# Plain and causal attention blocks with soft-tree feed-forward, eight sequences

A Trainium2 kernel in raw Bass, and a series of changes to it. Each change is traced through the code, then its result is given.

Sixteen phases of 64 slots each run attention over one sequence, first as a plain block and later, on that block's output, as a causal rotary block. In each slot PE computes one raw score unit `LEAD` slots ahead for the row maximum and one shifted key-major score tile, ACT exponentiates the tile, and DVE reduces maxima and, once per group, divides. The negated maxima are transposed into `shift_rows` and copied by DMA into row `SHIFT_ROW` of `q_stack`, so that the key-major matmul already contains the shift. Tables of slots place the finishing work of the previous phase and the preparation of the next one between these core steps. Every queue follows the same slot order, and named semaphores with per-engine counts order producers and consumers.

## The inputs

The reference program's inputs, by name, type and shape:

~~~text
L0_attn_a_x: float32 [8, 512, 256]
L0_attn_a_qkv_w: float32 [768, 256]
L0_attn_a_qkv_b: float32 [768]
L0_attn_a_out_w: float32 [256, 256]
L0_attn_a_out_b: float32 [256]
L0_attn_b_Wq: float32 [256, 256]
L0_attn_b_Wk: float32 [256, 256]
L0_attn_b_Wv: float32 [256, 256]
L0_attn_b_Wo: float32 [256, 256]
L0_ffn_Wq: float32 [256, 256]
L0_ffn_routers: float32 [255, 256]
L0_ffn_leaf_keys: float32 [256, 256]
L0_ffn_leaf_values: float32 [256, 256]
L0_ffn_Wout_w: float32 [256, 256]
L0_ffn_Wout_b: float32 [256]
~~~

## The kernel

This version passes the check below. Parts that the changes do not touch are left out, as marked.

~~~python
from contextlib import ExitStack
import numpy as np
import concourse.bass as bass
from concourse import mybir
F32 = mybir.dt.float32
BF16 = mybir.dt.bfloat16
ALU = mybir.AluOpType
ACT = mybir.ActivationFunctionType
AX_X = mybir.AxisListType.X
P = 128
BATCH, T, D = 8, 512, 256
HEADS = 16
DH = D // HEADS
PAIRS = DH // 2
TILES = T // P
KC = D // P
LEVELS = 8
LEAVES = 2 ** LEVELS
NODES = LEAVES - 1
EPS = 1e-5
THETA = 10000.0
SCALE = float(DH) ** -0.5
MASKED = -1e30
DMA = 16
GROUP = 4
GROUPS = HEADS // GROUP
COLS = 32
BLOCKS = P // COLS
VALUE = DH + 1
QUERY_PARTS = (0, 0, 0, 1, 1, 2)
KEY_PARTS = (0, 1, 2, 0, 1, 0)
SPLITS = len(QUERY_PARTS)
SPLIT_ROWS = SPLITS * DH
SHIFT_ROW = SPLIT_ROWS
STACK_ROWS = SPLIT_ROWS + 1
STEPS = GROUPS * TILES
SLOTS = STEPS * GROUP
GROUP_SLOTS = SLOTS // GROUPS
LEAD = 24
SHIFT_LAG = 2
MIX_LAG = 8
OUT_LAG = MIX_LAG + 1
TURN_LAG = MIX_LAG + 5
RING = 4
SCORE_BANKS = 3
PHASES = 2 * BATCH
AHEAD = 3
FINISH = (
    ("bias_input", 0, (), 1), ("bias_input", 1, (), 3),
    ("turn_attended", 0, (13,), 14), ("turn_attended", 1, (14,), 15),
    ("project_out", 0, (18, 19), 20), ("moments", 0, (), 21),
    ("project_out", 1, (21, 22), 23), ("moments", 1, (), 23), ("spread", 0, (), 24),
    ("normalize", 0, (), 27), ("normalize", 1, (), 28),
    ("turn_normed", 0, (30,), 31), ("turn_normed", 1, (31,), 32),
    ("gates", 0, (35, 37), 38), ("gates", 1, (38, 39), 40),
    ("leaves", 0, (), 42), ("leaves", 1, (), 43), ("leaves", 2, (), 44), ("leaves", 3, (), 45), ("leaves", 4, (), 46),
# ... lines 57 to 59 left out
PREPARE = (
# ... lines 61 to 63 left out
    ("heads_k", 0, (1, 2), 3), ("heads_k", 1, (3, 5), 6), ("heads_q", 0, (6, 7), 8), ("heads_q", 1, (10, 11), 12),
    ("values", 0, (26, 27), 28), ("values", 1, (43, 45), 46),
)
PREPARE_PLAIN = PREPARE + (
    ("high_k", 0, (), 3), ("rest_k", 0, (), 4), ("middle_k", 0, (), 5), ("low_k", 0, (), 6),
    ("high_k", 1, (), 6), ("rest_k", 1, (), 7), ("middle_k", 1, (), 8), ("low_k", 1, (), 9),
    ("high_q", 0, (), 8), ("rest_q", 0, (), 10), ("middle_q", 0, (), 11), ("low_q", 0, (), 12),
    ("high_q", 1, (), 12), ("rest_q", 1, (), 13), ("middle_q", 1, (), 14), ("low_q", 1, (), 15),
)
PREPARE_CAUSAL = PREPARE + (
    ("products_k", 0, (), 4), ("products_k", 1, (), 4), ("products_k", 2, (), 7), ("products_k", 3, (), 7),
    ("rotate_k", 0, (), 10), ("rotate_k", 1, (), 11), ("high_k", 0, (), 11), ("high_k", 1, (), 12),
    ("products_q", 0, (), 12), ("products_q", 1, (), 12), ("products_q", 2, (), 14), ("products_q", 3, (), 14),
    ("rest_k", 0, (), 12), ("rest_k", 1, (), 13), ("middle_k", 0, (), 13), ("middle_k", 1, (), 14),
    ("low_k", 0, (), 16), ("low_k", 1, (), 16), ("rotate_q", 0, (), 18), ("rotate_q", 1, (), 19),
    ("high_q", 0, (), 19), ("high_q", 1, (), 20), ("rest_q", 0, (), 20), ("rest_q", 1, (), 21),
    ("middle_q", 0, (), 21), ("middle_q", 1, (), 22), ("low_q", 0, (), 22), ("low_q", 1, (), 23),
)
PREPARE_FIRST = (
    ("moments", 0), ("spread", 0), ("normalize", 0), ("moments", 1), ("spread", 1), ("normalize", 1),
    ("turn_normed", 0), ("turn_normed", 1), ("heads_k", 0), ("heads_k", 1), ("high_k", 0), ("heads_q", 0),
    ("high_k", 1), ("heads_q", 1), ("rest_k", 0), ("rest_k", 1), ("middle_k", 0), ("high_q", 0), ("middle_k", 1),
    ("high_q", 1), ("low_k", 0), ("low_k", 1), ("rest_q", 0), ("rest_q", 1), ("middle_q", 0), ("middle_q", 1),
    ("low_q", 0), ("low_q", 1), ("values", 0), ("values", 1),
)
FINISH_LAST = (
    ("turn_attended", 0), ("turn_attended", 1), ("project_out", 0), ("moments", 0), ("spread", 0),
    ("project_out", 1), ("normalize", 0), ("moments", 1), ("spread", 1), ("normalize", 1), ("turn_normed", 0),
    ("gates", 0), ("turn_normed", 1), ("gates", 1),
    ("leaves", 0), ("leaves", 1), ("leaves", 2), ("leaves", 3), ("leaves", 4),
    ("leaves", 5), ("leaves", 6), ("leaves", 7), ("leaves", 8), ("leaves", 9),
    ("turn_leaves", 0), ("mix", 0), ("turn_leaves", 1), ("mix", 1),
)
LEAF_LEVELS = ((0, 1, 2, 3), (4, 5), (6,), (7,), (7,))
BANK_STEPS = ("turn_attended", "project_out", "turn_normed", "gates", "turn_leaves", "mix", "heads_k", "heads_q",
              "values")
PLAIN_DMAS, CAUSAL_DMAS = 2 * SPLITS, 4 * SPLITS
EVENTS = (
# ... lines 102 to 105 left out
    "rotated", "high", "rest", "middle", "low", "values_full", "values_ready", "stacked0", "stacked1",
    "x_loaded", "x_again", "moved", "kept", "stored",
)
def causal(n):
    return n >= PHASES - AHEAD or (n >= AHEAD and n % 2 == AHEAD % 2)
def element(n):
    if n >= PHASES - AHEAD:
        return n - PHASES + BATCH
    return n if n < AHEAD else (n - AHEAD) // 2 + (0 if causal(n) else AHEAD)
def alone(n):
    return n < 0 or n >= PHASES
def tiles(i, n):
    return range(2 * i, 2 * i + 2) if alone(n) else range(TILES)
def ready_late(m):
    return m in (1, AHEAD, PHASES - 1)
def work_of(n):
    if n > 0:
        yield from ((slots, slot, step, i, n - 1) for step, i, slots, slot in FINISH)
    for m in range(max(n + 1, 1), min(n + 3, PHASES)):
        for step, i, slots, slot in PREPARE_CAUSAL if causal(m) else PREPARE_PLAIN:
            slots, slot = [(max(at, 0) if ready_late(m) else at) + SLOTS * (m - 1 - n) for at in slots], \
                (max(slot, 0) if ready_late(m) else slot) + SLOTS * (m - 1 - n)
            if 0 <= slot < SLOTS:
                yield slots, slot, step, i, m
def schedule(n):
    due = {}
    for _, slot, step, i, m in sorted(work_of(n), key=lambda w: w[1]):
        due.setdefault(slot, []).append((step, i, m))
    return due
def matmul_schedule(n):
    due = {}
    for slots, _, step, i, m in sorted(work_of(n), key=lambda w: w[1]):
        for part, slot in enumerate(slots):
            due.setdefault(slot, []).append((step, i, m, part))
    return due
def score_unit(n, slot):
    n, unit = n + (slot + LEAD) // SLOTS, (slot + LEAD) % SLOTS
    return n, unit, unit // 16, unit % 16 // TILES, unit % TILES
def score_bank(n, unit):
    return (unit + n % 2) % SCORE_BANKS
def units_since(n, unit):
    before = [(p, u) for p in (n - 1, n) for u in range(SLOTS) if (p, u) < (n, unit)]
    return next(i for i, (p, u) in enumerate(reversed(before)) if score_bank(p, u) == score_bank(n, unit))
def shift_due(n, unit):
    return unit % 16 == SHIFT_LAG and 16 < n * SLOTS + unit < PHASES * SLOTS + 16
def out_due(n, slot):
    if slot % GROUP_SLOTS == (GROUP_SLOTS - GROUP + TURN_LAG) % GROUP_SLOTS and (n > 0 or slot >= TURN_LAG):
        return (slot // GROUP_SLOTS - (1 if TURN_LAG >= GROUP else 0)) % GROUPS
    return None
# ... lines 155 to 165 left out
class Count:
    def __init__(self):
        self.n = dict.fromkeys(EVENTS, 0)
        self.last_read = {}
    def add(self, event, times=1):
        self.n[event] += times
    def some(self, event, back=0):
        return self.n[event] > back
    def of(self, event, back=0):
        return self.n[event] - back
    def next(self, event):
        self.add(event)
        return self.of(event)
def build(nc, x, w, out):
    with ExitStack() as ctx:
        def sb(name, shape, dt=F32):
            return ctx.enter_context(nc.sbuf_tensor(name, shape, dt))
        def bank(name, shape):
            return ctx.enter_context(nc.psum_tensor(name, shape, F32))
        def sem(name):
            return ctx.enter_context(nc.semaphore(name))
# ... lines 187 to 205 left out
        def values_of(s):
            return v_flat[s][:, 0:TILES * HEADS * VALUE].rearrange("p (t h d) -> p t h d", t=TILES, h=HEADS)
# ... lines 208 to 221 left out
        def tiles_of(i):
            return scratch[:, i, :].rearrange("p (t n) -> p t n", t=TILES)
        def halves_of(i):
            return scratch[:, i, :].rearrange("p (c n) -> p c n", c=2)
        def staged(i, n):
            room = (x_kept, x_causal)[i // 2][:, 2 * (i % 2):2 * (i % 2) + 2, :].rearrange("p t n -> p (t n)")
            return room[:, 0:KC * n].rearrange("p (k n) -> p k n", k=KC)
# ... lines 229 to 232 left out
        def rest_of(which, m):
            return halves_of(1) if which == "q" and not causal(m) else halves_of(4)
# ... lines 235 to 239 left out
        def by_tile(bank):
            return bank[:, :].rearrange("p (t n) -> p t n", t=2)
        def by_head(bank):
            return bank[:, :].rearrange("p (q j c) -> p q j c", q=TILES, j=GROUP)
# ... lines 244 to 254 left out
        FIRST = ("a_k", "a_q", "a_v", "a_k_bias", "a_q_bias", "a_v_bias")
        FOLD = ("ffn_q", "routers", "leaf_values", "ffn_o", "ffn_bias")
        REST = ("a_o", "b_q", "b_k", "b_v", "b_o", "a_o_bias", "cosine", "sine")
        block = ctx.enter_context(nc.Block())
        def load_weight(eng, name, loaded):
# ... lines 260 to 270 left out
            else:
                at = FOLD.index(name)
                dst, src = staged(at, w[name].shape[1]), by_rows(w[name])
            eng.dma_start(dst, src).then_inc(loaded, DMA)
        def program(core, steps, opening, closing):
            def phase(n):
                due = schedule(n)
                for slot in range(SLOTS):
                    core(n, slot)
                    for step, i, m in due.get(slot, ()):
                        if step in steps:
                            steps[step](m, i, n, bank_of.get((step, i, m, n)))
            for step, i in PREPARE_FIRST:
                if step in steps:
                    steps[step](0, i, -1, bank_of.get((step, i, 0, -1)))
            opening()
            for n in range(PHASES):
                phase(n)
            closing()
            for step, i in FINISH_LAST:
                if step in steps:
                    steps[step](PHASES - 1, i, PHASES, bank_of.get((step, i, PHASES - 1, PHASES)))
        def stream(m, n):
            if n >= m:
                return x_causal if causal(m) else x_plain
            return x_in if not causal(m) else x_moved if m < PHASES - 1 else x_plain
        def kept(m):
            return x_kept if m < PHASES - 2 else x_moved if m < PHASES - 1 else x_plain
        @block.sync
        def _(sp):
            count = Count()
            def one(tensor, e):
                return tensor[e].rearrange("(t p) d -> p t d", p=P)
            def load_x(m):
                if count.some("normed"):
                    sp.wait_ge(on["normed"], count.of("normed"))
                    sp.nop(nofuse=True)
                sp.dma_start(x_in[:, :, :], one(x, element(m))).then_inc(on["x_loaded"], DMA)
            def load_again(m):
                if count.some("x_ready"):
                    sp.wait_ge(on["x_ready"], count.of("x_ready"))
                    sp.nop(nofuse=True)
                sp.dma_start(x_again[:, :, :], one(x, element(m))).then_inc(on["x_again"], DMA)
            def core(n, slot):
                if slot == 0:
                    if n > 0:
                        count.add("keyed_full", SLOTS)
                    else:
                        load_x(1)
                if slot == 10 and n + 2 < PHASES and not causal(n + 2):
                    load_x(n + 2)
                if slot == 40 and not causal(n):
                    load_again(n)
            def stack(m, which, part):
                dst = (q_stack if which == "q" else k_stack)[m % 2]
                held = on["stacked0"] if m % 2 == 0 else on["stacked1"]
                for r, holds in enumerate(QUERY_PARTS if which == "q" else KEY_PARTS):
                    if holds == part and causal(m):
                        for c in range(2):
                            rows = slice(r + SPLITS * PAIRS * c, r + SPLITS * PAIRS * (c + 1), SPLITS)
                            sp.dma_start(dst[rows, :, :], parts[which][part][:, c, :]).then_inc(held, DMA)
                    elif holds == part:
                        sp.dma_start(dst[r:SPLIT_ROWS:SPLITS, :, :], parts[which][part][:, :, :]).then_inc(held, DMA)
            def stack_high(which):
# ... lines 335 to 345 left out
            def stack_middle(which):
                def step(m, i, n, bank):
                    count.add("middle")
                    if i == 1:
                        sp.wait_ge(on["middle"], count.of("middle"))
                        sp.nop(nofuse=True)
                        stack(m, which, 1)
                return step
            def stack_low(which):
                def step(m, i, n, bank):
                    count.add("low")
                    if i == 1:
                        sp.wait_ge(on["low"], count.of("low"))
                        sp.nop(nofuse=True)
                        stack(m, which, 2)
                return step
            def normalize(m, i, n, bank):
                count.add("normed")
            def move():
# ... lines 365 to 368 left out
                if count.some("kept"):
                    sp.wait_ge(on["kept"], count.of("kept") * DMA)
                    sp.nop(nofuse=True)
                sp.dma_start(x_moved[:, :, :], x_plain[:, :, :]).then_inc(on["moved"], DMA)
                count.add("moved")
            def keep():
                sp.wait_ge(on["x_ready"], count.of("x_ready"))
                sp.nop(nofuse=True)
                sp.wait_ge(on["moved"], count.of("moved") * DMA)
                sp.nop(nofuse=True)
                sp.dma_start(x_kept[:, :, :], x_moved[:, :, :]).then_inc(on["kept"], DMA)
                count.add("kept")
            def project_out(m, i, n, bank):
                count.add("x_ready")
                if i == 1 and causal(m) and n < PHASES - AHEAD:
                    keep()
                    move()
            def mix(m, i, n, bank):
                count.add("x_ready")
                if i == 1 and m == 1:
                    keep()
                if i == 1 and m < 2:
                    move()
                if causal(m) and (i == 1 or alone(n)):
                    sp.wait_ge(on["x_ready"], count.of("x_ready"))
                    sp.nop(nofuse=True)
                    some = tiles(i, n)
                    sp.dma_start(one(out, element(m))[:, some[0]:some[-1] + 1, :],
                                 x_causal[:, some[0]:some[-1] + 1, :]).then_inc(on["stored"], DMA)
                    count.add("stored")
            def opening():
                pass
            def closing():
                pass
            sp.sem_inc(on["stored"], DMA)
            count.add("stored")
            load_x(0)
            for name in FIRST:
                load_weight(sp, name, first_loaded)
            for name in FOLD:
                load_weight(sp, name, fold_loaded)
            for name in REST:
                load_weight(sp, name, rest_loaded)
            program(core, dict(high_k=stack_high("k"), middle_k=stack_middle("k"),
                                          low_k=stack_low("k"), high_q=stack_high("q"),
                                          middle_q=stack_middle("q"), low_q=stack_low("q"),
                                          normalize=normalize, project_out=project_out, mix=mix),
                    opening, closing)
            sp.wait_ge(on["stored"], count.of("stored") * DMA)
        @block.gpsimd
        def _(pool):
# ... lines 420 to 423 left out
            for t in neg_max:
                pool.memset(t[:, :], 0.0).then_inc(constants, 1)
            for s in range(2):
                pool.memset(v_flat[s][:, TILES * HEADS * VALUE:], 0.0).then_inc(zeroed, 1)
                pool.memset(values_of(s)[:, :, :, DH:VALUE], 1.0).then_inc(constants, 1)
            pool.wait_ge(zeroed, 5)
            pool.affine_select(out=ident[:, :], in_=ident[:, :], compare_op=ALU.not_equal, fill=1.0, base=0,
                               pattern=[[-1, P]], channel_multiplier=1).then_inc(constants, 1)
            pool.affine_select(out=mask_b[:, T - P:], in_=mask_b[:, T - P:], compare_op=ALU.is_ge, fill=MASKED, base=0,
                               pattern=[[-1, P]], channel_multiplier=1).then_inc(constants, 1)
            ones = parts["k"][2][0:HEADS, 0, :]
            pool.memset(ones, 1.0).then_inc(ones_made, 1)
            pool.wait_ge(ones_made, 1)
            for s in range(2):
                pool.dma_start(k_stack[s][SHIFT_ROW:STACK_ROWS, :, :], ones).then_inc(ones_set, DMA)
            def send_shift(n, slot):
                n, unit, g, _, _ = score_unit(n, slot)
                if not shift_due(n, unit):
                    return
                n, g = (n, g - 1) if g else (n - 1, GROUPS - 1)
                pool.wait_ge(on["shift_row"], count.next("shift_row"))
                pool.nop(nofuse=True)
                sent = on["shift_sent0"] if g % 2 == 0 else on["shift_sent1"]
                row = q_stack[n % 2][SHIFT_ROW:STACK_ROWS, GROUP * g:GROUP * (g + 1), :]
                row = row.rearrange("o j (t b q) -> o (j t) b q", t=TILES, b=BLOCKS)
                for b in range(BLOCKS):
                    pool.dma_start(row[:, :, b, :], shift_rows[g % 2][COLS * b:COLS * b + GROUP * TILES, :])\
                      .then_inc(sent, DMA)
            def core(n, slot):
                send_shift(n, slot)
                step, r = slot // 4, slot % 4
                if r == 3:
                    count.add("exp_done", GROUP)
                    if causal(n):
                        kb = step % TILES
                        tile = probs[step % RING][:, :, P * kb:P * kb + P]
                        pool.wait_ge(on["exp_done"], count.of("exp_done"))
                        pool.nop(nofuse=True)
                        pool.affine_select(out=tile, in_=tile, compare_op=ALU.is_ge, fill=0.0, base=0,
                                           pattern=[[0, GROUP], [1, P]], channel_multiplier=-1)\
                            .then_inc(on["causal_done"], 1)
            def add_bias(dst, i, bias):
                two = dst[:, 2 * i:2 * i + 2, :]
                row = wide_bias[bias][:, :].unsqueeze(1).broadcast_to([P, 2, D])
                pool.tensor_tensor(two, two, row, ALU.add).then_inc(on["biased"], 1)
            def bias_input(m, i, n, bank):
                if not causal(m):
                    if i == 0:
                        pool.wait_ge(on["x_again"], count.next("x_again") * DMA)
                        pool.nop(nofuse=True)
                    add_bias(x_again, i, "a_o_bias")
            def spread_step(m, i, n, bank):
                pool.wait_ge(on["variance"], count.next("variance"))
                pool.nop(nofuse=True)
                some = slice(tiles(i, n)[0], tiles(i, n)[-1] + 1)
                pool.tensor_tensor(rstd[:, some], variance[:, some], minus_half[:, some], ALU.pow)\
                    .then_inc(on["rstd"], 1)
            def normalize(m, i, n, bank):
                count.add("normed")
            def products(which):
                def step(m, i, n, bank):
# ... lines 485 to 487 left out
                    if i % 2 == 0:
                        pool.wait_ge(on["raw_ready"], count.next("raw_ready"))
                        pool.nop(nofuse=True)
                    if i == 0 and count.some("rotated"):
# ... lines 492 to 497 left out
            def heads(m, i, n, bank):
                if not causal(m):
                    count.add("raw_ready")
            def rotate(m, i, n, bank):
                if causal(m):
                    count.add("rotated")
            def low_part(which):
                def step(m, i, n, bank):
                    if m == 0 and which == "k" and i == 0:
                        pool.wait_ge(ones_set, 2 * DMA)
                    pool.wait_ge(on["middle"], count.next("middle"))
                    pool.nop(nofuse=True)
                    pool.tensor_tensor(parts[which][2][:, i, :], rest_of(which, m)[:, i, :], parts[which][1][:, i, :],
                                       ALU.subtract).then_inc(on["low"], 1)
                return step
            def opening():
                pool.wait_ge(rest_loaded, DMA * len(REST))
                for slot in range(-LEAD, 0):
                    send_shift(0, slot)
            def closing():
                pass
            program(core, dict(bias_input=bias_input, spread=spread_step, normalize=normalize,
                                            heads_k=heads, heads_q=heads,
                                            products_k=products("k"), products_q=products("q"),
                                            rotate_k=rotate, rotate_q=rotate, low_k=low_part("k"),
                                            low_q=low_part("q")), opening, closing)
        @block.scalar
        def _(act):
            count = Count()
            act.wait_ge(first_loaded, DMA * len(FIRST))
            def core(n, slot):
                step, j = slot // GROUP, slot % GROUP
                kb = step % TILES
                q0 = P * kb if causal(n) else 0
                if j == 0:
                    if count.some("mixed_done", RING - 1):
                        act.wait_ge(on["mixed_done"], count.of("mixed_done", RING - 1))
                    count.add("mixed_done")
                act.wait_ge(on["keyed_full"], count.next("keyed_full"))
                act.activation(probs[step % RING][:, j, q0:T], ps_key[slot % 2][:, 0:T - q0], ACT.Exp,
                               scale=SCALE).then_inc(on["exp_done"], 1)
                ended = (GROUP_SLOTS - GROUP + OUT_LAG) % GROUP_SLOTS
                if slot % GROUP_SLOTS == ended and (n > 0 or slot >= GROUP_SLOTS):
                    copy_out((slot // GROUP_SLOTS - 1) % GROUPS, OUT_LAG // GROUP)
            def copy_out(g, begun):
                act.wait_ge(on["mixed_done"], count.of("mixed_done", begun))
                act.activation(out_raw[g % 2][:, :], ps_out[:, :], ACT.Copy).then_inc(on["out_ready"], 1)
            def opening():
                pass
            def closing():
                copy_out(GROUPS - 1, 0)
            def turn(m, i, n, bank):
                act.wait_ge(on["turned_full"], count.next("turned_full"))
                dst = turned_heads if n < m else turned_block
                act.activation(dst[:, :, 2 * P * i:2 * P * i + 2 * P],
                               bank[:, :].rearrange("p (k n) -> p k n", k=KC), ACT.Copy).then_inc(on["turned"], 1)
            def gates(m, i, n, bank):
                act.wait_ge(on["gates_full"], count.next("gates_full"))
                act.activation(tanh_gates[:, 2 * i:2 * i + 2, 0:NODES], by_tile(bank)[:, :, 0:NODES], ACT.Tanh,
                               scale=0.5).then_inc(on["gates"], 1)
            def heads(which):
                def step(m, i, n, bank):
                    act.wait_ge(on["heads_full"], count.next("heads_full"))
                    dst = raw[which][:, i, :]
                    if causal(m):
# ... lines 563 to 568 left out
            def high_part(which):
                def step(m, i, n, bank):
                    if causal(m):
                        act.wait_ge(on["rotated"], count.next("rotated"))
                    else:
                        act.wait_ge(on["raw_ready"], count.of("raw_ready"))
                    act.activation(parts[which][0][:, i, :], raw[which][:, i, :], ACT.Copy).then_inc(on["high"], 1)
                return step
            def middle_part(which):
                def step(m, i, n, bank):
                    act.wait_ge(on["rest"], count.next("rest"))
                    act.activation(parts[which][1][:, i, :], rest_of(which, m)[:, i, :], ACT.Copy)\
                       .then_inc(on["middle"], 1)
                return step
            def values(m, i, n, bank):
                count.add("values_full")
                if causal(m):
                    act.wait_ge(on["values_full"], count.of("values_full"))
                    act.activation(values_of(m % 2)[:, 2 * i:2 * i + 2, :, 0:DH],
                                   by_tile(bank).rearrange("p t (h d) -> p t h d", h=HEADS), ACT.Copy)\
                       .then_inc(on["values_ready"], 1)
# ... lines 590 to 594 left out
        def _(dve):
            count = Count()
            def largest(n, slot):
                n, unit, g, j, qt = score_unit(n, slot)
                if n < PHASES:
                    keys = P * (qt + 1) if causal(n) else T
                    dve.wait_ge(on["scores_full"], count.next("scores_full"))
                    src, dst = ps_max[score_bank(n, unit)][:, 0:keys], neg_max[g % 2][:, TILES * j + qt:TILES * j + qt + 1]
                    if causal(n):
# ... lines 604 to 610 left out
                if shift_due(n, unit):
                    h = (g + 1) % 2
                    sent = on["shift_sent0"] if h == 0 else on["shift_sent1"]
                    dve.wait_ge(on["max_done"], count.of("max_done", SHIFT_LAG + 1 if n < PHASES else 0))
                    if count.some(f"shift_sent{h}"):
                        dve.wait_ge(sent, count.of(f"shift_sent{h}") * DMA)
                    count.add(f"shift_sent{h}", BLOCKS)
                    dve.transpose(shift_rows[h][:, :], neg_max[h][:, :]).then_inc(on["shift_row"], 1)
            def divide(g, bank):
                turned = by_head(bank)
                if count.some("attended"):
                    dve.wait_ge(on["attended"], count.of("attended"))
                count.add("attended")
                dve.wait_ge(on["out_turned"], count.next("out_turned"))
                dve.reciprocal(inverse[:, :, :], turned[:, :, :, DH]).then_inc(on["inverse_done"], 1)
                dve.wait_ge(on["inverse_done"], count.next("inverse_done"))
                dst = attended[:, :, GROUP * DH * g:GROUP * DH * (g + 1)].rearrange("p q (j d) -> p q j d", j=GROUP)
                dve.tensor_tensor(dst, turned[:, :, :, 0:DH],
                                  inverse[:, :, :].unsqueeze(3).broadcast_to([P, TILES, GROUP, DH]), ALU.mult)\
                   .then_inc(on["attended"], 1)
            def core(n, slot):
                largest(n, slot)
                if out_due(n, slot) is not None:
                    divide(out_due(n, slot), bank_of["turn_out", n, slot])
            def opening():
                dve.wait_ge(constants, 6)
                dve.wait_ge(fold_loaded, DMA * len(FOLD))
                dve.wait_ge(fold_full, 1)
                for c in range(KC):
                    dve.tensor_copy(gate_w[:, c, 0:NODES], ps_max[c][:, 0:NODES]).then_inc(folded, 1)
                    dve.tensor_tensor(leaf_w[:, c, :], ps_key[c][:, 0:D], attended[:, 0, :], ALU.add)\
                       .then_inc(leaf_sum, 1)
                dve.wait_ge(leaf_sum, KC)
                dve.tensor_scalar(leaf_w[:, :, :], leaf_w[:, :, :], 2.0 ** -LEVELS, None, ALU.mult).then_inc(folded, 1)
                for slot in range(-LEAD, 0):
                    largest(0, slot)
            def closing():
                divide(GROUPS - 1, bank_of["turn_out", PHASES, 0])
            def add(m, i, bank, src):
                two = slice(2 * i, 2 * i + 2)
                dst = x_causal if causal(m) else x_plain
                dve.wait_ge(on["added_full"], count.next("added_full"))
                dve.tensor_tensor(dst[:, two, :], by_tile(bank), src[:, two, :], ALU.add).then_inc(on["x_ready"], 1)
                count.add("x_ready")
            def project_out(m, i, n, bank):
                if i == 0 and causal(m):
                    dve.wait_ge(on["kept"], count.of("kept") * DMA)
                    dve.wait_ge(on["stored"], count.next("stored") * DMA)
                elif not causal(m):
                    dve.wait_ge(on["biased"], count.next("biased"))
                    if i == 0 and count.some("moved"):
                        dve.wait_ge(on["moved"], count.of("moved") * DMA)
                add(m, i, bank, kept(m) if causal(m) else x_again)
                if i == 1 and causal(m) and n < PHASES - AHEAD:
                    count.add("kept")
                    count.add("moved")
            def mix(m, i, n, bank):
                add(m, i, bank, stream(m, n))
                if i == 1 and m < 2:
                    count.add("moved")
                    count.add("kept", m)
            def moments_step(m, i, n, bank):
                src = stream(m, n)
                if src is x_in and i == 0:
                    dve.wait_ge(on["x_loaded"], count.next("x_loaded") * DMA)
                elif src is x_moved and i == 0:
                    dve.wait_ge(on["moved"], count.of("moved") * DMA)
                elif n >= m or m == PHASES - 1:
                    dve.wait_ge(on["x_ready"], count.of("x_ready"))
                for t in (2 * i, 2 * i + 1):
                    last = dve.bn_stats(moments[:, t, :], src[:, t, :])
                last.then_inc(on["moments_done"], 1)
                count.add("moments_done")
            def spread_step(m, i, n, bank):
                dve.wait_ge(on["moments_done"], count.of("moments_done"))
                dve.nop(nofuse=True)
                some = tiles(i, n)
                for t in some:
                    last = dve.bn_aggr(spread[:, t, :], moments[:, t, :])
                last.then_inc(on["spread_done"], 1)
                dve.wait_ge(on["spread_done"], count.next("spread_done"))
                some = slice(some[0], some[-1] + 1)
                dve.tensor_scalar(variance[:, some], spread[:, some, 1], EPS, None, ALU.add)\
                   .then_inc(on["variance"], 1)
            def normalize(m, i, n, bank):
                src = stream(m, n)
                if i == 0 or alone(n):
                    dve.wait_ge(on["rstd"], count.next("rstd"))
                if i == 0:
                    if n < m and count.some("low"):
# ... lines 701 to 747 left out
            def rest_part(which):
                def step(m, i, n, bank):
                    dve.wait_ge(on["high"], count.next("high"))
                    if which == "q" and causal(m):
                        dve.wait_ge(on["low"], count.of("low"))
                    dve.tensor_tensor(rest_of(which, m)[:, i, :], raw[which][:, i, :], parts[which][0][:, i, :],
                                      ALU.subtract).then_inc(on["rest"], 1)
                    count.add("rest")
                return step
            def low_step(m, i, n, bank):
                count.add("low")
            def values(m, i, n, bank):
                dst = values_of(m % 2)[:, 2 * i:2 * i + 2, :, 0:DH]
                src = by_tile(bank).rearrange("p t (h d) -> p t h d", h=HEADS)
# ... lines 762 to 775 left out
        def _(pe):
            count = Count()
            def take(bank, event):
                if bank.name in count.last_read:
                    read, n = count.last_read[bank.name]
                    pe.wait_ge(on[read], count.of(read, count.n[read] - n))
                count.add(event)
                count.last_read[bank.name] = event, count.n[event]
            pe.wait_ge(constants, 6)
            pe.wait_ge(first_loaded, DMA * len(FIRST))
            def scores(n, unit, g, j, qt):
                if unit == 0:
                    held = on["stacked0"] if n % 2 == 0 else on["stacked1"]
# ... lines 789 to 797 left out
                pe.matmul(dst[:, 0:keys], q_stack[n % 2][0:SPLIT_ROWS, h, P * qt:P * qt + P],
                          k_stack[n % 2][0:SPLIT_ROWS, h, 0:keys], start=True, stop=True).then_inc(on["scores_full"], 1)
            def ahead(n, slot):
                n, unit, g, j, qt = score_unit(n, slot)
                if n < PHASES:
                    scores(n, unit, g, j, qt)
            def by_key(n, slot):
# ... lines 805 to 807 left out
                if kb == 0 and j == 0:
                    sent = on["shift_sent0"] if g % 2 == 0 else on["shift_sent1"]
                    count.add(f"shift_sent{g % 2}", BLOCKS)
                    pe.wait_ge(sent, count.of(f"shift_sent{g % 2}") * DMA)
                if count.some("exp_done", 1):
                    pe.wait_ge(on["exp_done"], count.of("exp_done", 1))
                count.add("exp_done")
                h = GROUP * g + j
                pe.matmul(ps_key[slot % 2][:, 0:T - q0], k_stack[n % 2][0:STACK_ROWS, h, P * kb:P * kb + P],
                          q_stack[n % 2][0:STACK_ROWS, h, q0:T], start=True, stop=True).then_inc(on["keyed_full"], 1)
            def mixed(n, step, begun):
                g, kb = step // TILES, step % TILES
                q0 = P * kb if causal(n) else 0
                if causal(n):
                    pe.wait_ge(on["causal_done"], count.next("causal_done"))
                else:
                    pe.wait_ge(on["exp_done"], count.of("exp_done", begun))
# ... lines 825 to 836 left out
            def turn_out(g, begun, bank):
                pe.wait_ge(on["out_ready"], count.of("out_ready", begun))
                take(bank, "attended")
                for qt in range(TILES):
                    last = pe.transpose(bank[:, P * qt:P * qt + P], out_raw[g % 2][:, P * qt:P * qt + P], ident[:, :])
                last.then_inc(on["out_turned"], 1)
            def core(n, slot):
                ahead(n, slot)
                if out_due(n, slot) is not None:
                    turn_out(out_due(n, slot), 1, bank_of["turn_out", n, slot])
                by_key(n, slot)
                if slot % GROUP == MIX_LAG % GROUP:
                    step = (slot - MIX_LAG) // GROUP
                    if step >= 0:
                        mixed(n, step, MIX_LAG - GROUP + 1)
                    elif n > 0:
                        mixed(n - 1, step + STEPS, MIX_LAG - GROUP + 1)
            def opening():
                pe.wait_ge(fold_loaded, DMA * len(FOLD))
                for c in range(KC):
                    for k in range(KC):
                        pe.matmul(ps_max[c][:, 0:NODES], staged(0, D)[:, k, P * c:P * c + P], staged(1, NODES)[:, k, :],
                                  start=(k == 0), stop=(k == KC - 1))
                for c in range(KC):
                    for k in range(KC):
                        last = pe.matmul(ps_key[c][:, 0:D], staged(2, D)[:, k, P * c:P * c + P], staged(3, D)[:, k, :],
                                         start=(k == 0), stop=(k == KC - 1))
                last.then_inc(fold_full, 1)
                pe.wait_ge(folded, KC + 1)
                pe.wait_ge(ones_set, 2 * DMA)
                for slot in range(-LEAD, 0):
                    ahead(0, slot)
            def closing():
                for late in range(MIX_LAG // GROUP):
                    step = STEPS - MIX_LAG // GROUP + late
                    mixed(PHASES - 1, step, SLOTS - GROUP * (step + 1))
                turn_out(GROUPS - 1, 0, bank_of["turn_out", PHASES, 0])
            def turn_tiles(src, i, bank):
                take(bank, "turned")
                for k in range(KC):
                    for t in range(2):
                        last = pe.transpose(by_tile(bank)[:, k, P * t:P * t + P], src[:, 2 * i + t, P * k:P * k + P],
                                            ident[:, :])
                last.then_inc(on["turned_full"], 1)
            def turn_attended(m, i, n, bank, parts):
                pe.wait_ge(on["attended"], count.of("attended"))
                turn_tiles(attended, i, bank)
            def turn_normed(m, i, n, bank, parts):
                pe.wait_ge(on["normed"], count.next("normed"))
                turn_tiles(normed_heads if n < m else normed_block, i, bank)
            def turn_leaves(m, i, n, bank, parts):
                if i == 0 or alone(n):
                    count.add("level_done", LEVELS + 1)
                    pe.wait_ge(on["level_done"], count.of("level_done"))
                turn_tiles(leaf_probs[(LEVELS - 1) % 2], i, bank)
# ... lines 892 to 902 left out
            def project_out(m, i, n, bank, parts):
                rows(turned_block, weights["b_o" if causal(m) else "a_o"], i, bank, D, "x_ready", parts, "added_full")
            def gates(m, i, n, bank, parts):
                rows(turned_block, gate_w, i, bank, NODES, "gates", parts, "gates_full")
            def mix(m, i, n, bank, parts):
                rows(turned_block, leaf_w, i, bank, D, "x_ready", parts, "added_full")
            def values(m, i, n, bank, parts):
                rows(turned_heads, weights["b_v" if causal(m) else "a_v"], i, bank, D, "values_ready", parts, "values_full")
            def heads(which):
# ... lines 912 to 940 left out
def by_pairs(weight):
    inner = weight.shape[1:]
    return np.moveaxis(weight.reshape((HEADS, PAIRS, 2) + inner), (0, 1, 2), (2, 1, 0)).reshape((D,) + inner)
def by_dims(weight):
    inner = weight.shape[1:]
    return np.moveaxis(weight.reshape((HEADS // 2, 2, DH) + inner), (0, 1, 2), (2, 0, 1)).reshape((D,) + inner)
def rope_tables():
    rates = np.float32(THETA) ** (-(np.float32(2.0) * np.arange(PAIRS, dtype=np.float32)) / np.float32(DH))
    angles = np.repeat(rates.astype(np.float32), HEADS)[:, None] * np.arange(T, dtype=np.float32)[None, :]
    return np.cos(angles).astype(np.float32), np.sin(angles).astype(np.float32)
def kernel(**inputs):
# ... lines 952 to 967 left out
    w = {n[3:]: nc.dram_tensor(n, v.shape, F32, kind="ExternalInput").ap() for n, v in arrays.items()}
    out = nc.dram_tensor("out", (BATCH, T, D), F32, kind="ExternalOutput").ap()
# ... lines 970 to 972 left out
~~~

## The check

Each version is built for the chip and then run in the instruction-level simulator with its race detector on. The run must end, and the outputs must be finite and agree with the reference within bounds. A version can fail by a data race (a PSUM bank conflict among them), a semaphore race, a deadlock, NaN or inf, wrong values, a read of memory that it has not written, or a refusal by the build. The simulator fills memory that was never written with NaN and refuses most reads of bytes that still belong to an earlier tile.

## Change 1, to the kernel above

~~~diff
--- before.py
+++ after.py
@@ -36,7 +36,7 @@
 STEPS = GROUPS * TILES
 SLOTS = STEPS * GROUP
 GROUP_SLOTS = SLOTS // GROUPS
-LEAD = 24
+LEAD = 28
 SHIFT_LAG = 2
 MIX_LAG = 8
 OUT_LAG = MIX_LAG + 1
@@ -79,6 +79,13 @@
     ("high_q", 0, (), 19), ("high_q", 1, (), 20), ("rest_q", 0, (), 20), ("rest_q", 1, (), 21),
     ("middle_q", 0, (), 21), ("middle_q", 1, (), 22), ("low_q", 0, (), 22), ("low_q", 1, (), 23),
 )
+LATE = {
+    ("moments", 0): ((), 0), ("moments", 1): ((), 1), ("spread", 0): ((), 1), ("normalize", 0): ((), 3),
+    ("normalize", 1): ((), 4), ("turn_normed", 0): ((6,), 7), ("turn_normed", 1): ((7,), 8),
+    ("heads_k", 0): ((9, 10), 10), ("heads_k", 1): ((11, 12), 12), ("heads_q", 0): ((15, 16), 16),
+    ("heads_q", 1): ((20, 20), 20), ("values", 0): ((26, 27), 28), ("values", 1): ((43, 45), 46),
+}
+LATE_BY = 9
 PREPARE_FIRST = (
     ("moments", 0), ("spread", 0), ("normalize", 0), ("moments", 1), ("spread", 1), ("normalize", 1),
     ("turn_normed", 0), ("turn_normed", 1), ("heads_k", 0), ("heads_k", 1), ("high_k", 0), ("heads_q", 0),
@@ -118,6 +125,14 @@
     return range(2 * i, 2 * i + 2) if alone(n) else range(TILES)
 def ready_late(m):
     return m in (1, AHEAD, PHASES - 1)
+def prepare_work(m):
+    for step, i, slots, slot in PREPARE_CAUSAL if causal(m) else PREPARE_PLAIN:
+        if not ready_late(m):
+            yield slots, slot, step, i
+        elif (step, i) in LATE:
+            yield *LATE[step, i], step, i
+        else:
+            yield slots, slot + LATE_BY, step, i
 def work_of(n):
     if n > 0:
         yield from ((slots, slot, step, i, n - 1) for step, i, slots, slot in FINISH)
@@ -293,7 +308,7 @@
         def stream(m, n):
             if n >= m:
                 return x_causal if causal(m) else x_plain
-            return x_in if not causal(m) else x_moved if m < PHASES - 1 else x_plain
+            return x_in if not causal(m) else x_plain if ready_late(m) else x_moved
         def kept(m):
             return x_kept if m < PHASES - 2 else x_moved if m < PHASES - 1 else x_plain
         @block.sync
@@ -512,8 +527,6 @@
                 return step
             def opening():
                 pool.wait_ge(rest_loaded, DMA * len(REST))
-                for slot in range(-LEAD, 0):
-                    send_shift(0, slot)
             def closing():
                 pass
             program(core, dict(bias_input=bias_input, spread=spread_step, normalize=normalize,
~~~

The change raises `LEAD` to 28, defines `LATE` and `prepare_work`, lets `stream` return `x_plain` for late causal phases, and drops the `send_shift` loop from pool's `opening`. Two things are to be checked: whether `moments_step` reads `x_plain` only after the writes it needs are awaited, and whether the first group's shift row is sent before `by_key` waits on `shift_sent0`.

In phase 2 the moments of phase 3 (`AHEAD`) now take `x_plain` from `stream`. Its writer is DVE's `mix` of phase 0, which raises `x_ready`. `moments_step` still tests `elif n >= m or m == PHASES - 1`, false for n = 2 and m = 3, and its other branches name other buffers, so `bn_stats` issues without a wait. The Trainium skill's page "VectorE: DVE Perf Modes" says same-engine program order does not make such a read safe. That risk lies in phase 2.

Phase 0 breaks earlier. With `LEAD` 28 the lead slots hold one due unit, 18, at slot -10: pool's send of group 0. DVE still transposes that group in its own `opening`, so `shift_row` is 1.

Pool's first send is now slot 6, unit 34, group 1. `count.next("shift_row")` yields 1, already reached. DVE first fills `shift_rows[1]` at its slot 6, and it is held at slot 1, because PE waits in `by_key` of slot 0 for `shift_sent0` 64, which nobody sends. Pool's slot 6 core precedes `low_k`, so the DMA reads an unwritten `shift_rows[1]`.

Verdict: it reads memory that it has not written, or goes out of bounds.

Result: the version read memory that it had not written, or went out of bounds.

~~~text
RuntimeError: Attempt to read data for sbuf tensor shift_rows1 (id: 56) accessed memory that's uninitialized
~~~

## Change 2, to the kernel above

~~~diff
--- before.py
+++ after.py
@@ -311,7 +311,21 @@
                     sp.wait_ge(on["x_ready"], count.of("x_ready"))
                     sp.nop(nofuse=True)
                 sp.dma_start(x_again[:, :, :], one(x, element(m))).then_inc(on["x_again"], DMA)
+            def send_shift(n, slot):
+                n, unit, g, _, _ = score_unit(n, slot)
+                if not shift_due(n, unit):
+                    return
+                n, g = (n, g - 1) if g else (n - 1, GROUPS - 1)
+                sp.wait_ge(on["shift_row"], count.next("shift_row"))
+                sp.nop(nofuse=True)
+                sent = on["shift_sent0"] if g % 2 == 0 else on["shift_sent1"]
+                row = q_stack[n % 2][SHIFT_ROW:STACK_ROWS, GROUP * g:GROUP * (g + 1), :]
+                row = row.rearrange("o j (t b q) -> o (j t) b q", t=TILES, b=BLOCKS)
+                for b in range(BLOCKS):
+                    sp.dma_start(row[:, :, b, :], shift_rows[g % 2][COLS * b:COLS * b + GROUP * TILES, :])\
+                      .then_inc(sent, DMA)
             def core(n, slot):
+                send_shift(n, slot)
                 if slot == 0:
                     if n > 0:
                         count.add("keyed_full", SLOTS)
@@ -397,7 +411,8 @@
                                  x_causal[:, some[0]:some[-1] + 1, :]).then_inc(on["stored"], DMA)
                     count.add("stored")
             def opening():
-                pass
+                for slot in range(-LEAD, 0):
+                    send_shift(0, slot)
             def closing():
                 pass
             sp.sem_inc(on["stored"], DMA)
@@ -512,8 +527,6 @@
                 return step
             def opening():
                 pool.wait_ge(rest_loaded, DMA * len(REST))
-                for slot in range(-LEAD, 0):
-                    send_shift(0, slot)
             def closing():
                 pass
             program(core, dict(bias_input=bias_input, spread=spread_step, normalize=normalize,
~~~

The change adds `send_shift` to the sync program, in `core` and `opening`, and removes the call from pool's `opening` while pool's `core` stays as it was. Two things are to be checked: whether sync's wait on `shift_row` never precedes a stack DMA that this count depends on, and whether `shift_sent0` and `shift_sent1` count exactly one transfer of each group's row.

With `LEAD` 24 a shift is due at slot -6 and then at slots 10, 26, 42 and 58. Sync's wait at slot 42 needs DVE to pass unit 2 of the next phase, whose stacks sync issues up to `low_q` 1 at slot 23, while unit 0 is scored at slot 40. The waits at 10 and 26 concern stacks of the previous phase. Sync's order therefore holds, and its own count, 1 in `opening` and 2 at slot 10, fits the transposes.

Pool still calls `send_shift` from `core`. Group 1's row therefore adds 4 × 16 to `shift_sent1` from each queue, 128 where `by_key` waits for 64 at slot 16.

That miscount is met second. Pool's count started at zero and skipped slot -6, so at slot 10 it waits for `shift_row` 1, which group 0's transpose raised. The DMA it then issues reads `shift_rows[1]`, which DVE writes in the second transpose, raising `shift_row` to 2. No printed pool wait covers that write, so the read races with it.

Verdict: it fails with a data race.

Result: the version failed with a data race.

~~~text
RaceCondition: Single-core race (core 0)
READ(shift_rows1) without proper synchronization with prior op WRITE(shift_rows1) which is DVE instruction #77, but this READ is only synchronized with DVE instructions through #73. The current op is SDMA packets on SWDGE queue 0 (qPoolDynamic) engines 0,1,2,3,4,5,6,7,8,9,10,11,12,13,14,15 (#2 on engine 0).
Prior Instruction I-5721 : DVE StreamTranspose wait:S[max_done]>=32 out=[dt.bfloat16@shift_rows1_set:[[32, 128], [1, 32]]] in=[dt.bfloat16@neg_max1_set:[[32, 128], [1, 32]]]  update:S[shift_row]++1
[cut]
~~~

## Change 3, to the kernel above

~~~diff
--- before.py
+++ after.py
@@ -512,8 +512,6 @@
                 return step
             def opening():
                 pool.wait_ge(rest_loaded, DMA * len(REST))
-                for slot in range(-LEAD, 0):
-                    send_shift(0, slot)
             def closing():
                 pass
             program(core, dict(bias_input=bias_input, spread=spread_step, normalize=normalize,
~~~

The change removes the loop over the lead slots that calls `send_shift` from pool's `opening`. Two things are to be checked: whether the first group's row reaches `q_stack` and raises `shift_sent0` before `by_key` needs it, and whether pool's count of `shift_row` in `core` matches the transpose that filled the `shift_rows` buffer being sent.

With `LEAD` 24 the lead slots cover units 0 to 23, and `shift_due` accepts only unit 18, at slot -6: the send of phase 0's group 0. In pool's `core` the due slots are 10, 26, 42 and 58, carrying groups 1, 2, 3 and the next 0. `shift_sent0` therefore gets nothing before slot 26.

PE's `by_key` at slot 0 waits for `shift_sent0` 4 × 16 = 64. It issues no key matmul, so `keyed_full` stays 0 and ACT waits for 1 in its first `core`, ahead of every later step. `middle` stays at the 4 of `PREPARE_FIRST`. Pool reaches `("low_k", 0, (), 6)` of phase 1, waits for `middle` 5, and never gets to slots 10 or 26. DVE stops at slot 1, since PE has scored only units 0 to 24. The circle is PE, ACT, pool and back to PE.

The second place is also wrong: at slot 10 pool would wait for `shift_row` 1 while sending `shift_rows[1]`, which the second transpose fills. Pool is already stuck at slot 6, so that fault is not reached.

Verdict: it deadlocks.

Result: the version deadlocked.

~~~text
DeadlockException: Deadlock detected!
simulate(): machine quiescent with 31 timeline(s) still parked — deadlock:
  core 0 I-101: parked on SemWait { wait: SyncWait { sync_type: semaphore, id: 130, ant_name: Some("high"), wait_mode: sem_ge_imm, wait_value: Some(6), wait_reg: None }, receive_overhead_ns: 0 }
  core 0 I-2059: parked on SemWait { wait: SyncWait { sync_type: semaphore, id: 105, ant_name: Some("keyed_full"), wait_mode: sem_ge_imm, wait_value: Some(1), wait_reg: None }, receive_overhead_ns: 8 }
  core 0 I-2061: parked on DeviceAcquire { device: Engine { engine: Activation, component: WAIT_STAGE }, role: OTHER, parts: DeviceParts { mask: 65535, mode: 0 } }
  core 0 I-2063: parked on DeviceAcquire { device: Engine { engine: Activation, component: WAIT_STAGE }, role: OTHER, parts: DeviceParts { mask: 65535, mode: 0 } }
[cut]
~~~

## Change 4, to the kernel above

~~~diff
--- before.py
+++ after.py
@@ -36,7 +36,7 @@
 STEPS = GROUPS * TILES
 SLOTS = STEPS * GROUP
 GROUP_SLOTS = SLOTS // GROUPS
-LEAD = 24
+LEAD = 28
 SHIFT_LAG = 2
 MIX_LAG = 8
 OUT_LAG = MIX_LAG + 1
@@ -79,6 +79,13 @@
     ("high_q", 0, (), 19), ("high_q", 1, (), 20), ("rest_q", 0, (), 20), ("rest_q", 1, (), 21),
     ("middle_q", 0, (), 21), ("middle_q", 1, (), 22), ("low_q", 0, (), 22), ("low_q", 1, (), 23),
 )
+LATE = {
+    ("moments", 0): ((), 0), ("moments", 1): ((), 1), ("spread", 0): ((), 1), ("normalize", 0): ((), 3),
+    ("normalize", 1): ((), 4), ("turn_normed", 0): ((6,), 7), ("turn_normed", 1): ((7,), 8),
+    ("heads_k", 0): ((9, 10), 10), ("heads_k", 1): ((11, 12), 12), ("heads_q", 0): ((15, 16), 16),
+    ("heads_q", 1): ((20, 20), 20), ("values", 0): ((26, 27), 28), ("values", 1): ((43, 45), 46),
+}
+LATE_BY = 9
 PREPARE_FIRST = (
     ("moments", 0), ("spread", 0), ("normalize", 0), ("moments", 1), ("spread", 1), ("normalize", 1),
     ("turn_normed", 0), ("turn_normed", 1), ("heads_k", 0), ("heads_k", 1), ("high_k", 0), ("heads_q", 0),
@@ -118,15 +125,21 @@
     return range(2 * i, 2 * i + 2) if alone(n) else range(TILES)
 def ready_late(m):
     return m in (1, AHEAD, PHASES - 1)
+def prepare_work(m):
+    for step, i, slots, slot in PREPARE_CAUSAL if causal(m) else PREPARE_PLAIN:
+        if not ready_late(m):
+            yield slots, slot, step, i
+        elif (step, i) in LATE:
+            yield *LATE[step, i], step, i
+        else:
+            yield slots, slot + LATE_BY, step, i
 def work_of(n):
     if n > 0:
         yield from ((slots, slot, step, i, n - 1) for step, i, slots, slot in FINISH)
     for m in range(max(n + 1, 1), min(n + 3, PHASES)):
-        for step, i, slots, slot in PREPARE_CAUSAL if causal(m) else PREPARE_PLAIN:
-            slots, slot = [(max(at, 0) if ready_late(m) else at) + SLOTS * (m - 1 - n) for at in slots], \
-                (max(slot, 0) if ready_late(m) else slot) + SLOTS * (m - 1 - n)
-            if 0 <= slot < SLOTS:
-                yield slots, slot, step, i, m
+        for slots, slot, step, i in prepare_work(m):
+            if 0 <= slot + SLOTS * (m - 1 - n) < SLOTS:
+                yield tuple(at % SLOTS for at in slots), slot % SLOTS, step, i, m
 def schedule(n):
     due = {}
     for _, slot, step, i, m in sorted(work_of(n), key=lambda w: w[1]):
@@ -311,7 +324,21 @@
                     sp.wait_ge(on["x_ready"], count.of("x_ready"))
                     sp.nop(nofuse=True)
                 sp.dma_start(x_again[:, :, :], one(x, element(m))).then_inc(on["x_again"], DMA)
+            def send_shift(n, slot):
+                n, unit, g, _, _ = score_unit(n, slot)
+                if not shift_due(n, unit):
+                    return
+                n, g = (n, g - 1) if g else (n - 1, GROUPS - 1)
+                sp.wait_ge(on["shift_row"], count.next("shift_row"))
+                sp.nop(nofuse=True)
+                sent = on["shift_sent0"] if g % 2 == 0 else on["shift_sent1"]
+                row = q_stack[n % 2][SHIFT_ROW:STACK_ROWS, GROUP * g:GROUP * (g + 1), :]
+                row = row.rearrange("o j (t b q) -> o (j t) b q", t=TILES, b=BLOCKS)
+                for b in range(BLOCKS):
+                    sp.dma_start(row[:, :, b, :], shift_rows[g % 2][COLS * b:COLS * b + GROUP * TILES, :])\
+                      .then_inc(sent, DMA)
             def core(n, slot):
+                send_shift(n, slot)
                 if slot == 0:
                     if n > 0:
                         count.add("keyed_full", SLOTS)
@@ -397,7 +424,8 @@
                                  x_causal[:, some[0]:some[-1] + 1, :]).then_inc(on["stored"], DMA)
                     count.add("stored")
             def opening():
-                pass
+                for slot in range(-LEAD, 0):
+                    send_shift(0, slot)
             def closing():
                 pass
             sp.sem_inc(on["stored"], DMA)
@@ -436,21 +464,7 @@
             pool.wait_ge(ones_made, 1)
             for s in range(2):
                 pool.dma_start(k_stack[s][SHIFT_ROW:STACK_ROWS, :, :], ones).then_inc(ones_set, DMA)
-            def send_shift(n, slot):
-                n, unit, g, _, _ = score_unit(n, slot)
-                if not shift_due(n, unit):
-                    return
-                n, g = (n, g - 1) if g else (n - 1, GROUPS - 1)
-                pool.wait_ge(on["shift_row"], count.next("shift_row"))
-                pool.nop(nofuse=True)
-                sent = on["shift_sent0"] if g % 2 == 0 else on["shift_sent1"]
-                row = q_stack[n % 2][SHIFT_ROW:STACK_ROWS, GROUP * g:GROUP * (g + 1), :]
-                row = row.rearrange("o j (t b q) -> o (j t) b q", t=TILES, b=BLOCKS)
-                for b in range(BLOCKS):
-                    pool.dma_start(row[:, :, b, :], shift_rows[g % 2][COLS * b:COLS * b + GROUP * TILES, :])\
-                      .then_inc(sent, DMA)
             def core(n, slot):
-                send_shift(n, slot)
                 step, r = slot // 4, slot % 4
                 if r == 3:
                     count.add("exp_done", GROUP)
@@ -512,8 +526,6 @@
                 return step
             def opening():
                 pool.wait_ge(rest_loaded, DMA * len(REST))
-                for slot in range(-LEAD, 0):
-                    send_shift(0, slot)
             def closing():
                 pass
             program(core, dict(bias_input=bias_input, spread=spread_step, normalize=normalize,
@@ -675,7 +687,7 @@
                     dve.wait_ge(on["x_loaded"], count.next("x_loaded") * DMA)
                 elif src is x_moved and i == 0:
                     dve.wait_ge(on["moved"], count.of("moved") * DMA)
-                elif n >= m or m == PHASES - 1:
+                elif n >= m or src is x_plain:
                     dve.wait_ge(on["x_ready"], count.of("x_ready"))
                 for t in (2 * i, 2 * i + 1):
                     last = dve.bn_stats(moments[:, t, :], src[:, t, :])
~~~

The change raises `LEAD` to 28, schedules late preparations from a `LATE` table and `LATE_BY` through `prepare_work`, and moves `send_shift` from the pool queue to sync. Two things are to be checked: whether sync's in-order waits on `shift_row` never block a DMA that the same count depends on, and whether late phases' steps keep their producer order and fill `q_stack` and `k_stack` before `scores` reads them.

With `LEAD` 28 sync waits on `shift_row` at slot -10 and then at slots 6, 22, 38 and 54 (not 54 in the last phase), for 1 and then 4n + 2 to 4n + 5. DVE raises it in `largest` in the same slots and order. Slots 6 and 22 concern units of phase n, whose stacks left sync in the phase before. Slot 38 needs unit 2 of phase n + 1. Its stacks end at `low_q` 1, slot 23, or 23 + 9 = 32 for a late causal phase, so they are already issued. Pool no longer sends, so each row adds exactly 4 × 16.

`LATE` keeps the chain ascending: moments 0 and 1, spread 1, normalize 3 and 4, turns read at 7 and 8, heads_k at 10 and 12, heads_q at 16 and 20. The rest moves by 9: `products_k` starts at 13, `products_q` at 21 and `high_q` of a plain phase at 17 and 21, each after its heads. heads_k 1 is read at slot 12, before turn_attended takes a bank at 13.

Unit 0 of the next phase is scored at slot 64 - 28 = 36, four slots after the last stack, so every producer precedes PE's wait.

Verdict: it passes the check.

Result: the version passed the check.

## Change 5, to the kernel above

~~~diff
--- before.py
+++ after.py
@@ -311,7 +311,21 @@
                     sp.wait_ge(on["x_ready"], count.of("x_ready"))
                     sp.nop(nofuse=True)
                 sp.dma_start(x_again[:, :, :], one(x, element(m))).then_inc(on["x_again"], DMA)
+            def send_shift(n, slot):
+                n, unit, g, _, _ = score_unit(n, slot)
+                if not shift_due(n, unit):
+                    return
+                n, g = (n, g - 1) if g else (n - 1, GROUPS - 1)
+                sp.wait_ge(on["shift_row"], count.next("shift_row"))
+                sp.nop(nofuse=True)
+                sent = on["shift_sent0"] if g % 2 == 0 else on["shift_sent1"]
+                row = q_stack[n % 2][SHIFT_ROW:STACK_ROWS, GROUP * g:GROUP * (g + 1), :]
+                row = row.rearrange("o j (t b q) -> o (j t) b q", t=TILES, b=BLOCKS)
+                for b in range(BLOCKS):
+                    sp.dma_start(row[:, :, b, :], shift_rows[g % 2][COLS * b:COLS * b + GROUP * TILES, :])\
+                      .then_inc(sent, DMA)
             def core(n, slot):
+                send_shift(n, slot)
                 if slot == 0:
                     if n > 0:
                         count.add("keyed_full", SLOTS)
~~~

The change gives the sync program its own `send_shift`, called from its `core`, and leaves pool's `send_shift` calls in place. Two things are to be checked: whether sync's count of `shift_row` matches the transpose that filled the `shift_rows` buffer it sends, and whether `shift_sent0` and `shift_sent1` reach the values awaited in `by_key` and `largest` only once the transfers concerned have finished.

Sync's new `send_shift` runs only from `core`, so its private count of `shift_row` starts at zero there. With `LEAD` 24 the first due unit, 18, falls at slot -6, which, of the two senders, only pool visits, in its `opening`. Sync's first send is slot 10, unit 34, group 1, and `count.next("shift_row")` gives 1. DVE raised 1 for group 0 in `shift_rows[0]`. Group 1 is the second transpose, into `shift_rows[1]`, and raises 2. The DMA therefore reads `shift_rows[1]` without a wait covering its write, and every later sync send is one transpose behind as well.

Pool sends the same row and adds 4 × 16 to `shift_sent1`, and sync adds another 4 × 16. `by_key` at slot 16 and `largest` before group 3's transpose at slot 42 both wait for 64. The Trainium skill's page "DMA: Bandwidth & Descriptors" says engines finish independently, so 64 of 128 can be a mixture with copies still in flight.

The wait in `by_key` meets this second fault at slot 16 at the soonest. Sync's unsynchronized read of `shift_rows[1]` at slot 10 comes first.

Verdict: it fails with a data race.

Result: the version failed with a data race.

~~~text
RaceCondition: Single-core race (core 0)
READ(shift_rows1) without proper synchronization with prior op WRITE(shift_rows1) which is DVE instruction #77, but this READ is only synchronized with DVE instructions through #73. The current op is SDMA packets on HWDGE queue of SP (qSPDynamicHW) engines 0,1,2,3,4,5,6,7,8,9,10,11,12,13,14,15 (#39 on engine 0).
Prior Instruction I-5721 : DVE StreamTranspose wait:S[max_done]>=32 out=[dt.bfloat16@shift_rows1_set:[[32, 128], [1, 32]]] in=[dt.bfloat16@neg_max1_set:[[32, 128], [1, 32]]]  update:S[shift_row]++1
[cut]
~~~

## Change 6, on top of change 4

~~~diff
--- before.py
+++ after.py
@@ -36,7 +36,7 @@
 STEPS = GROUPS * TILES
 SLOTS = STEPS * GROUP
 GROUP_SLOTS = SLOTS // GROUPS
-LEAD = 28
+LEAD = 24
 SHIFT_LAG = 2
 MIX_LAG = 8
 OUT_LAG = MIX_LAG + 1
@@ -306,7 +306,7 @@
         def stream(m, n):
             if n >= m:
                 return x_causal if causal(m) else x_plain
-            return x_in if not causal(m) else x_moved if m < PHASES - 1 else x_plain
+            return x_in if not causal(m) else x_plain if ready_late(m) else x_moved
         def kept(m):
             return x_kept if m < PHASES - 2 else x_moved if m < PHASES - 1 else x_plain
         @block.sync
~~~

The change returns `LEAD` to 24 and makes `stream` give `x_plain` for every late causal phase read before its own output exists. Two things are to be checked: whether `x_plain` still holds the needed element, with its writes awaited, through `moments_step` and `normalize` of phase `AHEAD`, and whether `send_shift` delivers each group's row before `by_key` uses it under the shorter lead.

Phase 3 (`AHEAD`) is prepared in phase 2 and works on element 0, as phase 0 does. DVE's `mix` of phase 0 writes that output to `x_plain` in phase 1 and raises `x_ready`. The version it starts from has `elif n >= m or src is x_plain:` in `moments_step`, so both moments, at slots 0 and 1, wait for every counted `x_ready`. `normalize` reads `x_plain` at slots 3 and 4 of the same DVE queue. The next writer, `project_out` of phase 1, is on DVE too, at slots 20 and 23, and it waits for `moved` first and then for `added_full`, which PE raises after its waits for `normed` at slots 6 and 7, so those reads are complete. Phase 15 took `x_plain` already.

With `LEAD` 24, sync sends at slot -6 and then at slots 10, 26, 42 and 58 (not 58 in the last phase), waiting for `shift_row` 1 and then 4n + 2 to 4n + 5, the numbers DVE's transposes raise. `by_key` uses the rows at slots 0, 16, 32 and 48, six slots after each send, and waits for 64 per row. `largest` awaits the earlier sends before it refills a buffer.

Late stacks end at slot 32, before unit 0 at slot 40 and the slot 42 wait.

Verdict: it passes the check.

Result: the version passed the check.
